# A change to a kernel

A Trainium2 kernel in raw Bass. Each change is traced through the code before it is run; then its result is given, and at the end why.

## The inputs

From the reference program:

~~~python
kernel_name = 'mk_sandwich_d2_jaxref_r8_7b5e5b'
~~~

The reference program's inputs, by name, type and shape:

~~~text
L0_attn_x: float32 [8, 256, 128]
L0_attn_w_qkv: float32 [384, 128]
L0_attn_w_out: float32 [128, 128]
L0_attn_b_out: float32 [128]
L0_attn_norm_g: float32 [1, 16, 1, 1]
L0_attn_norm_b: float32 [1, 16, 1, 1]
L0_ffn_Wqkv: float32 [6, 128, 3072]
L0_ffn_q_scale: float32 [6, 64]
L0_ffn_k_scale: float32 [6, 64]
L0_ffn_Wo: float32 [6, 1024, 128]
L0_ffn_ln_g: float32 [6, 128]
L0_ffn_ln_b: float32 [6, 128]
L0_ffn_W1: float32 [6, 128, 682]
L0_ffn_b1: float32 [6, 682]
L0_ffn_W2: float32 [6, 341, 128]
L0_ffn_b2: float32 [6, 128]
L1_attn_Wq: float32 [128, 128]
L1_attn_Wk: float32 [128, 128]
L1_attn_Wv: float32 [128, 128]
L1_attn_Wo: float32 [128, 128]
L1_attn_rel_emb: float32 [32, 16]
L1_ffn_gate_w: float32 [128, 8]
L1_ffn_gate_b: float32 [8]
L1_ffn_w1: float32 [8, 128, 512]
L1_ffn_b1: float32 [8, 512]
L1_ffn_w2: float32 [8, 512, 128]
L1_ffn_b2: float32 [8, 128]
~~~

## The kernel

This version passes the check below. Parts that the changes do not touch are left out, as marked.

~~~python
from contextlib import ExitStack
import concourse.bass as bass
from concourse import mybir
from concourse.alu_op_type import AluOpType as ALU
ACT = mybir.ActivationFunctionType
F32 = mybir.dt.float32
BF16 = mybir.dt.bfloat16
AX = mybir.AxisListType.X
P = 128
B, S, DIM, H = 8, 256, 128, 16
TOK = B * S
DEPTH = 6
ITEMS = DEPTH * B
DH = 64
PAIRS = H // 2
WIN = 32
NW = S // WIN
FF = int(DIM * 4 * 2 / 3)
FFR = FF - 2 * P
HD = DIM // H
NE, EF = 8, 512
# ... lines 22 to 28 stand in the diff
    COL[_name] = (NCONST, NCONST + _width)
    NCONST += _width
EARLY = COL["rot"][0]
LN_S1 = 0
LN_S2 = LN_S1 + 3 * (B // 2)
# ... lines 34 to 37 left out
def unit_b(j):
    return LN_S1 + (3 * j + 2 if j < B // 2 - 1 else 3 * j + 1)
# ... lines 40 to 48 stand in the diff
        eng.wait_ge(s, value)
def build(nc, a, out):
    ctx = ExitStack()
    with ctx:
        def sb(name, shape, dt=F32):
            return ctx.enter_context(nc.sbuf_tensor(name, shape, dt))
        def sem(name):
            return ctx.enter_context(nc.semaphore(name))
        bank = [ctx.enter_context(nc.psum_tensor(f"bank{i}", [P, 512], F32)) for i in range(5)]
        obank = ctx.enter_context(nc.psum_tensor("obank", [P, 2, 512], F32))
        lnbank = ctx.enter_context(nc.psum_tensor("lnbank", [P, 512], F32))
        vbank = lnbank
        cst = sb("cst", [P, NCONST])
        cbf = sb("cbf", [P, P + 2 * 512], BF16)
        def const(name):
            return cst[:, COL[name][0]:COL[name][1]]
        ident, onesm, blk = const("ident"), const("onesm"), const("blk")
        ident_bf = cbf[:, 0:P]
# ... lines 67 to 73 stand in the diff
        lnt = sb("lnt", [P, 512])
        lnv = sb("lnv", [P, 4])
        lnr = sb("lnr", [P, 4])
        wqk = sb("wqk", [P, 2 * H * DH])
        wv = sb("wv", [P, H * DH])
        wo = sb("wo", [P, PAIRS, DIM])
        w1 = sb("w1", [P, 2 * FF])
        w2 = sb("w2", [P, 3, DIM])
        lng = sb("lng", [P, DEPTH])
        lnb = sb("lnb", [P, DEPTH])
        b2c = sb("b2c", [P, DEPTH])
        b1a = sb("b1a", [P, 3, DEPTH])
# ... lines 86 to 102 stand in the diff
        mx = sb("mx", [P, 2, PAIRS])
        sh = sb("sh", [P, 2, 512])
        px = sb("px", [P, 2, 512])
        pT = sb("pT", [P, 2, 512])
        rd = sb("rd", [P, 2, PAIRS])
        ao = sb("ao", [P, 2, 512])
        aoT = sb("aoT", [P, PAIRS, S])
        ge = sb("ge", [P, 3, S])
        hT = sb("hT", [P, 3, S])
        vflat = vp[:, :, :, :].rearrange("p w q n -> p (w q n)")
# ... lines 113 to 119 stand in the diff
        s1nr, s1qg, s1o, s1y = (aoTf[:, 512 * i:512 * i + 512] for i in range(4))
        s1kv = rotf[:, 1024:2048].rearrange("p (i n) -> p i n", i=4)
        s1bd = rotf[:, 2048:2560].rearrange("p (c n) -> p c n", c=4)
        s1bv = rotf[:, 2560:2562]
# ... lines 124 to 162 left out
        ysq = sh[:, 1, :]
        yn = px[:, 0, :]
# ... lines 165 to 171 stand in the diff
        stored = sem("stored")
        vp_cleared = sem("vp_cleared")
        cleared, tab_done, masks_cast = sem("cleared"), sem("tab_done"), sem("masks_cast")
        ln_mean, ln_d, ln_sq, ln_var, ln_eps, ln_rstd, ln_wide, ln_done = (
            sem("ln_" + n) for n in ("mean", "d", "sq", "var", "eps", "rstd", "wide", "done"))
        s1 = {n: sem("s1_" + n) for n in ("wt", "wts", "xt", "x", "qkv", "sb", "g", "bd", "u", "pr", "n2",
                                          "n2m", "nr", "rn", "qg", "o", "os", "y", "ys", "x1")}
        z_ready = sem("z_ready")
# ... lines 180 to 188 stand in the diff
        o_full, rd_done, ao_done = sem("o_full"), sem("rd_done"), sem("ao_done")
        z1_done, xf_ready, ffn_in = sem("z1_done"), sem("xf_ready"), sem("ffn_in")
        ge_done, h_done = sem("ge_done"), sem("h_done")
        s3 = {n: sem("s3_" + n) for n in ("w", "proj", "part", "qk", "qm", "v", "full", "add", "mx", "px", "pn", "rdn",
                                          "ptf", "pts", "pv", "ot", "y", "ys", "u", "ub")}
        x2_ready, x3_ready = sem("x2_ready"), sem("x3_ready")
        s4 = {n: sem("s4_" + n) for n in ("gate", "xc", "xt", "xts", "d", "ex", "hf", "relu", "of", "ofr", "om", "acc",
# ... lines 196 to 202 left out
        def _(sp):
# ... lines 204 to 208 left out
            for col, name in enumerate(("L0_attn_norm_g", "L0_attn_norm_b")):
                per_head = a[name].rearrange("o h c d -> h (o c d)")
                sp.dma_start(nrm[:, col:col + 1], bass.AP(per_head.tensor, 0, [[1, H], [0, HD], [1, 1]])).then_inc(ld_s1, 16)
            sp.dma_start(relv[:, :], a["L1_attn_rel_emb"]).then_inc(ld_const, 16)
            sp.dma_start(work[:, 2], a["window_masks"].rearrange("p (r n) -> p r n", r=2)).then_inc(ld_tables, 16)
            sp.dma_start(cst[:, EARLY:], a["consts"][:, EARLY:]).then_inc(ld_tables, 16)
# ... lines 215 to 224 stand in the diff
                sp.dma_start(wo[:, :, :], a["L0_ffn_Wo"][l].rearrange("(c p) n -> p c n", p=P)).then_inc(ld_o, 16)
            def load_w1(l):
                sp.dma_start(w1[:, :], a["L0_ffn_W1"][l]).then_inc(ld_w1, 16)
# ... lines 228 to 235 stand in the diff
            load_w1(0)
            load_w2(0)
            for t, name in ((lng, "L0_ffn_ln_g"), (lnb, "L0_ffn_ln_b"), (b2c, "L0_ffn_b2")):
                sp.dma_start(t[:, :], a[name].rearrange("l p -> p l"), allow_slow_non_contiguous=True).then_inc(ld_vec, 16)
            for half, t in ((0, b1a), (1, b1g)):
                for c in range(3):
                    n = P if c < 2 else FFR
                    lo = half * FF + c * P
                    sp.dma_start(t[0:n, c, :], a["L0_ffn_b1"][:, lo:lo + n].rearrange("l p -> p l"), allow_slow_non_contiguous=True).then_inc(ld_vec, 16)
# ... lines 245 to 252 left out
            def load_xs(t, b, odd):
                wait(sp, z_ready, t + 1)
# ... lines 255 to 294 stand in the diff
                layer(l, False, False)
            layer(DEPTH - 1, False, True)
            sp.wait_ge(p_full, 8 * ITEMS)
# ... lines 298 to 300 left out
            src = a["L1_attn_Wo"].rearrange("(g j d) n -> j d g n", g=4, j=4)
# ... lines 302 to 314 left out
        def _(pe):
            def ln_mean_pe(src, w, u, b=lnbank):
                wait(pe, ln_done, u)
                nc.tensor.matmul(b[:, 0:w], onesm, src, start=True, stop=True).then_inc(ln_mean, 1)
            def ln_var_pe(w, u, b=lnbank):
                pe.wait_ge(ln_sq, u + 1)
                for i in range(w // P):
                    mm = nc.tensor.matmul(b[:, 2 * i:2 * i + 2], lnsq[:, i * P:i * P + P], onesm[:, 0:2], start=True, stop=True)
                mm.then_inc(ln_var, 1)
            def ln_wide_pe(w, u, b=lnbank):
                pe.wait_ge(ln_rstd, u + 1)
                for i in range(w // P):
                    mm = nc.tensor.matmul(b[:, i * P:i * P + P], lnr[:, i:i + 1].broadcast_to([P, P]), ident,
                                          start=True, stop=True)
                mm.then_inc(ln_wide, 1)
# ... lines 330 to 388 left out
                    nc.tensor.matmul(obank[:, 1, :], blk, s1pr, start=True, stop=True).then_inc(s1["n2"], 1)
# ... lines 390 to 400 left out
            for j in range(B // 2 + 1):
                for slot in range(9):
                    if j < B // 2:
# ... lines 404 to 427 stand in the diff
            def values(i, w, odd):
                if w == 0:
                    pe.wait_ge(ld_v, (i // B) * 16 + 16)
                wait(pe, v_done, 8 * i + 2 * w)
                for o in range(2):
                    mm = nc.tensor.matmul(vbank[64 * o:64 * o + 64, :], xs[:, odd, (2 * w + 1) * WIN:(2 * w + 3) * WIN],
# ... lines 434 to 446 stand in the diff
                        lo = r * P + w * WIN
                        keys = kT[:, 4 * g + q, :, lo:lo + 2 * WIN].rearrange("p o (s j) -> p o s j", s=2)
                        mm = nc.tensor.matmul(s[WIN * w:WIN * w + WIN, q * P:q * P + P], qT[:, 4 * g + q, lo:lo + WIN],
                                              keys if w % 2 else keys[:, :, ::-1, :], start=False, stop=True,
                                              skip_group_check=True)
                mm.then_inc(sc_full, 1)
            def turn_probs(i, k):
                pe.wait_ge(px_done, 4 * i + k + 1)
                wait(pe, pt_done, 8 * i + PT_PROBS[k])
                for q in range(4):
                    mm = nc.tensor.transpose(bank[4][:, q * P:q * P + P], px[:, k % 2, q * P:q * P + P], ident)
                mm.then_inc(pt_full, 1)
            def weigh(i, k):
# ... lines 460 to 464 left out
                for q in range(4):
                    for w in range(4):
                        mm = nc.tensor.matmul(obank[WIN * w:WIN * w + WIN, q // 2, (q % 2) * VB:(q % 2) * VB + VB],
                                              pT[:, k % 2, q * P + w * WIN:q * P + w * WIN + WIN],
                                              vp[:, 4 * r + w, 4 * g + q, :], start=True, stop=True)
                mm.then_inc(o_full, 1)
            def turn_out(i, k):
                pe.wait_ge(ao_done, 4 * i + k + 1)
                pe.wait_ge(pt_done, 8 * i + PT_OUT[k])
# ... lines 474 to 559 stand in the diff
            step(2, 0, True, True, True, False)
# ... lines 561 to 709 left out
        def _(act):
            def ln_sq_act(w, u):
                act.wait_ge(ln_d, u + 1)
                nc.scalar.activation(lnsq[:, 0:w], lnd[:, 0:w], ACT.Square).then_inc(ln_sq, 1)
# ... lines 714 to 724 left out
            def attend1(j, slot):
# ... lines 726 to 734 left out
                if slot == 5:
                    act.wait_ge(s1["o"], j + 1)
                    for bb in range(2):
                        last = nc.scalar.activation(s1o[:, bb * 256:bb * 256 + 256], obank[:, 0, bb * 256:bb * 256 + 256],
                                                    ACT.Identity, bias=s1bv[:, bb:bb + 1], scale=nrm[:, 0:1])
                    last.then_inc(s1["os"], 1)
# ... lines 741 to 745 left out
            for j in range(B // 2 + 1):
                for slot in range(9):
# ... lines 748 to 772 stand in the diff
                    last = nc.scalar.copy(qT[:, pairs, r * P:r * P + P], src)
                else:
                    lo = WIN + r * P
                    nc.scalar.copy(kT[0:64, pairs, 0, lo:lo + P], src[0:64])
                    last = nc.scalar.copy(kT[64:P, pairs, 1, lo:lo + P], src[64:P])
                last.then_inc(t_done, 1)
            def exps(i, k):
                act.wait_ge(sh_done, 4 * i + k + 1)
                wait(act, pt_full, 8 * i + (PT_PROBS[k - 2] + 1 if k >= 2 else PT_PROBS[k + 2] - 7))
                nc.scalar.activation(px[:, k % 2, :], sh[:, k % 2, :], ACT.Exp).then_inc(px_done, 1)
            def take_probs(i, k):
                act.wait_ge(pt_full, 8 * i + PT_PROBS[k] + 1)
                wait(act, o_full, 4 * i + k - 1)
                nc.scalar.copy(pT[:, k % 2, :], bank[4][:, :]).then_inc(pt_done, 1)
            def take_out(i, k):
                r, g = k // 2, k % 2
                act.wait_ge(pt_full, 8 * i + PT_OUT[k] + 1)
                if k == 0:
                    wait(act, po_full, i)
                nc.scalar.copy(aoT[:, 4 * g:4 * g + 4, r * P:r * P + P],
                               bank[4][:, :].rearrange("p (a n) -> p a n", a=4)).then_inc(pt_done, 1)
# ... lines 794 to 840 stand in the diff
            step(1, 1, True, True, False, False)
# ... lines 842 to 929 left out
        def _(dve):
            tt, red = nc.vector.tensor_tensor, nc.vector.tensor_reduce
            def ln_d_dve(src, w, u, b=lnbank):
                dve.wait_ge(ln_mean, u + 1)
                tt(lnd[:, 0:w], src, b[:, 0:w], ALU.subtract).then_inc(ln_d, 1)
            def ln_eps_dve(w, u, b=lnbank):
                dve.wait_ge(ln_var, u + 1)
                nc.vector.tensor_scalar(lnv[:, 0:w // P], b[:, 0:2 * (w // P)].rearrange("p (i o) -> p i o", o=2)[:, :, 0],
                                        1e-5, None, ALU.add).then_inc(ln_eps, 1)
            def ln_out_dve(dst, w, u, b=lnbank):
                dve.wait_ge(ln_wide, u + 1)
                tt(dst, lnd[:, 0:w], b[:, 0:w], ALU.mult).then_inc(ln_done, 1)
# ... lines 942 to 989 left out
                    nc.vector.tensor_scalar(s1n2, obank[:, 1, :], 1e-24, None, ALU.max).then_inc(s1["n2m"], 1)
# ... lines 991 to 1006 left out
            nc.vector.tensor_copy(maskv, work[:, 2]).then_inc(masks_cast, 1)
            dve.wait_ge(ld_vec, 16 * 11)
            rotc = const("rot").rearrange("p (k r d) -> p k r d", k=4, r=2)
            for k in range(2):
                scale = scales[:, k, :, :]
                tt(tab[:, :, 2 * k, :, :], rotc[:, 2 * k].unsqueeze(1).broadcast_to([P, DEPTH, 2, DH]),
# ... lines 1013 to 1044 stand in the diff
                wait(dve, px_done, 4 * i + k - 1)
                tt(heads(sh[:, k % 2, :]), heads(bank[b][:, :]), mx[:, k % 2, :].unsqueeze(2).broadcast_to([P, PAIRS, DH]),
                   ALU.subtract).then_inc(sh_done, 1)
            def divide_out(i, k):
                b = k % 2
                dve.wait_ge(o_full, 4 * i + k + 1)
                o = obank[:, :, 0:2 * VB].rearrange("p c (h n) -> p c h n", n=DH + 1)
                nc.vector.reciprocal(rd[:, b, :].rearrange("p (c h) -> p c h", c=2), o[:, :, :, DH]).then_inc(rd_done, 1)
                dve.wait_ge(rd_done, 4 * i + k + 1)
                wait(dve, pt_full, 8 * i + (PT_OUT[k - 2] + 1 if k >= 2 else PT_OUT[k + 2] - 7))
                tt(ao[:, b, :].rearrange("p (c h n) -> p c h n", c=2, h=4), o[:, :, :, 0:DH],
                   rd[:, b, :].rearrange("p (c h) -> p c h", c=2).unsqueeze(3).broadcast_to([P, 2, 4, DH]),
                   ALU.mult).then_inc(ao_done, 1)
            def add_attention(i):
                dve.wait_ge(po_full, i + 1)
                z = Z[:, i % B, :]
# ... lines 1061 to 1111 stand in the diff
            step(3, 1, True, True, True)
            with dve.Fori(4, ITEMS - 1, 2) as t:
# ... lines 1114 to 1277 left out
        @block.gpsimd
        def _(pool):
# ... lines 1280 to 1312 stand in the diff
            step(3, 1, True, True, True)
            with pool.Fori(4, ITEMS - 1, 2) as t:
# ... lines 1315 to 1323 left out
            for k in (0, 2):
                src = s3w[:, k * P:k * P + P].rearrange("p (h o d) -> p h o d", o=2, d=HD // 2)
                dst = s3w[:, k * P + P:k * P + 2 * P].rearrange("p (h o d) -> p h o d", o=2, d=HD // 2)
                nc.gpsimd.tensor_scalar(dst[:, :, 0, :], src[:, :, 1, :], -1.0, None, ALU.mult)
                last = nc.gpsimd.tensor_copy(dst[:, :, 1, :], src[:, :, 0, :])
# ... lines 1329 to 1373 left out
def constants():
# ... lines 1375 to 1383 left out
    half = np.arange(0, DH, 2, dtype=f)
# ... lines 1385 to 1390 left out
    scale = base[None, :] ** power[:, None]
    scale = np.concatenate([scale, scale], -1).astype(f)
    sign = np.where(np.arange(DH) < DH // 2, -1.0, 1.0).astype(f)
    cos, sin = np.cos(freqs), np.sin(freqs)
    inv = f(1.0) / scale
    rot = np.stack([cos * scale * f(8), sin * scale * sign * f(8), cos * inv, sin * inv * sign])
# ... lines 1397 to 1400 left out
    cos, sin, down = np.cos(emb), np.sin(emb), f(1.0 / math.sqrt(HD))
# ... lines 1402 to 1407 left out
    c["onehot"][bucket, np.arange(384)] = 1.0
    c["onehot"][:, dist < 0] = 0.0
    c["neg"] = np.tile(np.where(dist < 0, -1e9, 0.0).astype(f), (P, 1))
    e = np.arange(NE)
# ... lines 1412 to 1418 stand in the diff
    def own_first(m):
        return np.concatenate([m[:, WIN:], m[:, :WIN]], 1)
    tile = np.tile(np.concatenate([own_first(hidden), hidden] * 2, 0), (1, PAIRS))
    first = tile.copy()
    first[0:WIN] = np.tile(own_first(np.where(key < 0, -1e30, hidden)), (1, PAIRS))
# ... lines 1424 to 1444 left out
~~~

## The check

Each version is built for the chip and then run in the instruction-level simulator with its race detector on. The run must end, and the outputs must be finite and agree with the reference within bounds. A version can fail by a data race, a semaphore race, a deadlock, NaN or inf, wrong values, a read of memory that it has not written, or a refusal by the build. The simulator fills memory that was never written with NaN and refuses most reads of bytes that still belong to an earlier tile.

## Change 1, to the kernel above

~~~diff
--- before.py
+++ after.py
@@ -22,7 +22,7 @@
 VB = 2 * (DH + 1)
 KW = WIN + S
 WIDTHS = [("ident", P), ("onesm", P), ("blk", P), ("headm", H), ("onehot", 384), ("neg", 384), ("ones", WIN),
-          ("mhalf", PAIRS), ("rot", 4 * 2 * DH), ("rope", 4 * S), ("lower", NE * NE), ("upper", NE * NE)]
+          ("mhalf", H), ("rot", 4 * 2 * DH), ("rope", 4 * S), ("lower", NE * NE), ("upper", NE * NE)]
 COL = {}
 NCONST = 0
 for _name, _width in WIDTHS:
@@ -40,9 +40,9 @@
 JOBS = [job for n in range(0, H, 4)
         for job in ((0, range(n, n + 4)), (1, range(n, n + 2)), (1, range(n + 2, n + 4)))]
 NJ = len(JOBS)
-SC_BANK = (3, 2, 2, 3)
-PT_PROBS = (0, 1, 4, 5)
-PT_OUT = (2, 3, 6, 7)
+LAG = 4
+PT_PROBS = (0, 2, 4, 6)
+PT_OUT = (1, 3, 5, 7)
 GATE_OPS, TAIL_OPS = 13, 6
 def wait(eng, s, value):
     if not isinstance(value, int) or value > 0:
@@ -67,7 +67,8 @@
         maskv = cbf[:, P:].rearrange("p (r n) -> p r n", r=2)
         X = sb("X", [P, B, S])
         Z = sb("Z", [P, B, S])
-        work = sb("work", [P, 4, 2, 512])
+        qk = sb("qk", [P, 16, 512])
+        work = qk[:, 8:16, :].rearrange("p (k a) n -> p k a n", k=4)
         xin = work[:, 0:2].rearrange("p k a (i m) -> p (k a i) m", m=DIM)
         lnd = sb("lnd", [P, 512])
         lnsq = sb("lnsq", [P, 512])
@@ -86,17 +87,15 @@
         b1g = sb("b1g", [P, 3, DEPTH])
         scales = sb("scales", [P, 2, DEPTH, DH])
         tab = sb("tab", [P, DEPTH, 4, 2, DH])
-        touch = sb("touch", [P, 8])
         xs = sb("xs", [P, 2, KW])
         xf = sb("xf", [P, S])
-        sq = work[:, 0]
-        n2 = sb("n2", [P, 2, PAIRS])
-        n2m = sb("n2m", [P, 2, PAIRS])
-        rn = sb("rn", [P, 2, PAIRS])
+        n2 = sb("n2", [P, 2, H])
+        n2m = sb("n2m", [P, 2, H])
+        rn = sb("rn", [P, 2, H])
         qn = work[:, 1]
         t1 = work[:, 2]
         t2 = work[:, 3]
-        rot = sb("rot", [P, 8, 512])
+        rot = qk[:, 0:8, :]
         qT = sb("qT", [P, PAIRS, S])
         kT = sb("kT", [P, PAIRS, 2, KW])
         vp = sb("vp", [P, NW, PAIRS, VB])
@@ -113,7 +112,11 @@
         qTf = qT[:, :, :].rearrange("p a t -> p (a t)")
         aoTf = aoT[:, :, :].rearrange("p a t -> p (a t)")
         kTf = kT[:, :, :, :].rearrange("p a b t -> p (a b t)")
-        rotf = rot[:, :, :].rearrange("p c n -> p (c n)")
+        rotf = rot.rearrange("p c n -> p (c n)")
+        def square_of(c):
+            return 8 + 2 * ((c // 2) % 2) + c % 2
+        def swapped_of(c):
+            return 12 + 2 * ((c // 2) % 2) + c % 2
         w1raw = rotf[:, 0:512].rearrange("p (c m) -> p c m", c=4)
         w1t = rotf[:, 512:1024]
         s1xn, s1q, s1pr, s1n2 = (qTf[:, 512 * i:512 * i + 512] for i in range(4))
@@ -165,7 +168,8 @@
         outs = px[:, 1, :]
         ld_tables = sem("ld_tables")
         ld_const, ld_x, ld_s1, ld_vec = sem("ld_const"), sem("ld_x"), sem("ld_s1"), sem("ld_vec")
-        ld_q, ld_k, ld_v = sem("ld_q"), sem("ld_k"), sem("ld_v")
+        ld_qk = [[sem(f"ld_{n}{half}") for half in range(2)] for n in "qk"]
+        ld_v = sem("ld_v")
         ld_o, ld_w1, ld_w2 = sem("ld_o"), sem("ld_w1"), sem("ld_w2")
         ld_s3, ld_s4, ld_gate = sem("ld_s3"), sem("ld_s4"), sem("ld_gate")
         rel_in = sem("rel_in")
@@ -180,9 +184,9 @@
         xs_ready = sem("xs_ready")
         p_full, v_full, t_full = sem("p_full"), sem("v_full"), sem("t_full")
         v_even = [sem("v_even0"), sem("v_even1")]
-        raw_done, v_done, t_done = sem("raw_done"), sem("v_done"), sem("t_done")
+        v_done, t_done = sem("v_done"), sem("t_done")
         sq_done, n2_done, n2_raw, rn_done = sem("sq_done"), sem("n2_done"), sem("n2_raw"), sem("rn_done")
-        qn_done, t1_done, t2_done, rot_done = sem("qn_done"), sem("t1_done"), sem("t2_done"), sem("rot_done")
+        parts_done, sum_done, rot_done = sem("parts_done"), sem("sum_done"), sem("rot_done")
         sc_full, po_full, hd_full, ct_full = sem("sc_full"), sem("po_full"), sem("hd_full"), sem("ct_full")
         mx_done, sh_done, px_done = sem("mx_done"), sem("sh_done"), sem("px_done")
         pt_full, pt_done = sem("pt_full"), sem("pt_done")
@@ -215,10 +219,9 @@
             for k, name in enumerate(("L0_ffn_q_scale", "L0_ffn_k_scale")):
                 sp.dma_start(scales[:, k, :, :].rearrange("p l d -> p (l d)"),
                              a[name].rearrange("l d -> (l d)").partition_broadcast(P)).then_inc(ld_vec, 16)
-            def load_q(l):
-                sp.dma_start(wqk[:, 0:H * DH], a["L0_ffn_Wqkv"][l, :, 0:H * DH]).then_inc(ld_q, 16)
-            def load_k(l):
-                sp.dma_start(wqk[:, H * DH:2 * H * DH], a["L0_ffn_Wqkv"][l, :, H * DH:2 * H * DH]).then_inc(ld_k, 16)
+            def load_qk(l, kind, half):
+                lo = kind * H * DH + half * 512
+                sp.dma_start(wqk[:, lo:lo + 512], a["L0_ffn_Wqkv"][l, :, lo:lo + 512]).then_inc(ld_qk[kind][half], 16)
             def load_v(l):
                 sp.dma_start(wv[:, :], a["L0_ffn_Wqkv"][l, :, 2 * H * DH:3 * H * DH]).then_inc(ld_v, 16)
             def load_o(l):
@@ -228,8 +231,9 @@
             def load_w2(l):
                 sp.dma_start(w2[:, 0:2, :], a["L0_ffn_W2"][l, 0:2 * P, :].rearrange("(c p) n -> p c n", p=P)).then_inc(ld_w2, 16)
                 sp.dma_start(w2[0:FFR, 2, :], a["L0_ffn_W2"][l, 2 * P:FF, :]).then_inc(ld_w2, 16)
-            load_q(0)
-            load_k(0)
+            for half in range(2):
+                for kind in range(2):
+                    load_qk(0, kind, half)
             load_v(0)
             sp.wait_ge(cleared, 1)
             load_o(0)
@@ -255,40 +259,48 @@
                 wait(sp, v_full, 4 * t - 4)
                 sp.dma_start(xs[0:64, odd, WIN:KW], Z[0:64, b, :]).then_inc(xs_ready, 16)
                 sp.dma_start(xs[64:P, odd, WIN + 1:KW], Z[64:P, b, 0:S - 1]).then_inc(xs_ready, 16)
-            def spread_values(t, j):
-                sp.wait_ge(v_done, 8 * t + 2 * j + 2)
-                for slot, w in ((0, 2 * j), (1, 2 * j + 2)):
-                    for o in range(2):
-                        if w < NW:
-                            rows = slice(64 * o + WIN * slot, 64 * o + WIN * slot + WIN)
-                            sp.dma_start(vp[rows, w].rearrange("p q n -> p (q n)"),
-                                         vp[rows, 2 * j + 1].rearrange("p q n -> p (q n)")).then_inc(v_even[w // 4], 16)
+            def spread_values(t, j, slot):
+                w = 2 * j + 2 * slot
+                for o in range(2):
+                    rows = slice(64 * o + WIN * slot, 64 * o + WIN * slot + WIN)
+                    sp.dma_start(vp[rows, w].rearrange("p q n -> p (q n)"),
+                                 vp[rows, 2 * j + 1].rearrange("p q n -> p (q n)")).then_inc(v_even[w // 4], 16)
             def layer(l, first, last):
                 for n in range(B):
                     t = l * B + n
-                    spread_values(t, 0)
+                    sp.wait_ge(v_done, 8 * t + 2)
+                    spread_values(t, 0, 0)
+                    spread_values(t, 0, 1)
                     if n == B - 1 and not last:
-                        sp.wait_ge(p_full, 8 * t + 6)
-                        load_q(l + 1)
+                        for kind in range(2):
+                            sp.wait_ge(p_full, 8 * t + 5 + kind)
+                            load_qk(l + 1, kind, 0)
                     if n < B - 1 or not last:
                         load_xs(t + 1, (n + 1) % B, (n + 1) % 2)
-                    spread_values(t, 1)
+                    sp.wait_ge(v_done, 8 * t + 4)
+                    spread_values(t, 1, 0)
+                    wait(sp, o_full, 4 * t)
+                    spread_values(t, 1, 1)
                     if n == B - 1 and not last:
-                        sp.wait_ge(p_full, 8 * t + 8)
-                        load_k(l + 1)
-                    if n == 0 and not first:
-                        sp.wait_ge(po_full, t)
-                        load_o(l)
+                        for kind in range(2):
+                            sp.wait_ge(p_full, 8 * t + 7 + kind)
+                            load_qk(l + 1, kind, 1)
                     if n == 1 and not first:
                         sp.wait_ge(hd_full, 3 * t - 3)
                         load_w1(l)
                         sp.wait_ge(ct_full, t - 1)
                         load_w2(l)
-                    spread_values(t, 2)
+                    sp.wait_ge(v_done, 8 * t + 6)
+                    spread_values(t, 2, 0)
+                    spread_values(t, 2, 1)
                     if n == B - 1 and not last:
                         sp.wait_ge(v_full, 4 * t + 4)
                         load_v(l + 1)
-                    spread_values(t, 3)
+                    if n == 0 and not first:
+                        sp.wait_ge(po_full, t)
+                        load_o(l)
+                    sp.wait_ge(v_done, 8 * t + 8)
+                    spread_values(t, 3, 0)
             load_xs(0, 0, 0)
             layer(0, True, False)
             with sp.Fori(1, DEPTH - 1) as l:
@@ -404,24 +416,23 @@
                         attend1(j, slot)
                     norm_units(j, slot)
             def projection(t, s, odd):
-                r, kind, half = s // 4, (s // 2) % 2, s % 2
+                r, half, kind = s // 4, (s // 2) % 2, s % 2
                 if s == 0:
                     pe.wait_ge(xs_ready, 32 * t + 32)
-                    pe.wait_ge(ld_q, (t // B) * 16 + 16)
-                if s == 2:
-                    pe.wait_ge(ld_k, (t // B) * 16 + 16)
-                wait(pe, t_done, 8 * t + s - 2)
-                if isinstance(t, int) and (t, s) == (0, 2):
-                    pe.wait_ge(raw_done, 1)
+                if s < 4:
+                    pe.wait_ge(ld_qk[kind][half], (t // B) * 16 + 16)
+                wait(pe, t_done, 8 * t + s - LAG)
+                if isinstance(t, int) and t == 0 and 2 <= s <= LAG:
+                    pe.wait_ge(parts_done, s - 1)
                 lo = kind * H * DH + half * 512
                 nc.tensor.matmul(bank[s % 2][:, :], xs[:, odd, WIN + r * P:WIN + r * P + P], wqk[:, lo:lo + 512],
                                  start=True, stop=True).then_inc(p_full, 1)
             def turn(i, c, s, last=False):
-                pe.wait_ge(rot_done, 8 * i + c + 1)
-                if last:
+                pe.wait_ge(rot_done, 4 * i + c // 2 + 1)
+                if last and s >= 1:
                     pe.wait_ge(t_done, 8 * i + c - 1)
                 else:
-                    pe.wait_ge(raw_done, 8 * i + c + 2)
+                    pe.wait_ge(parts_done, 8 * i + c + LAG)
                 for q in range(4):
                     mm = nc.tensor.transpose(bank[(s + 1) % 2][:, q * P:q * P + P], rot[:, c, q * P:q * P + P], ident)
                 mm.then_inc(t_full, 1)
@@ -434,13 +445,11 @@
                                           wv[:, :].rearrange("p (a o d) -> p o a d", o=2, d=DH)[:, o],
                                           start=True, stop=True)
                 mm.then_inc(v_full, 1)
-            def scores(i, k, *free):
+            def scores(i, k):
                 r, g = k // 2, k % 2
-                if g == 0:
-                    pe.wait_ge(t_done, 8 * i + 4 * r + 4)
-                for bank_free, count in free:
-                    wait(pe, bank_free, count)
-                s = bank[SC_BANK[k]]
+                pe.wait_ge(t_done, 8 * i + 2 * k + 2)
+                wait(pe, sh_done, 4 * i + k)
+                s = bank[3]
                 nc.tensor.matmul(s[:, :], ident_bf, maskv[:, r, :], start=True, stop=False, skip_group_check=True)
                 for q in range(4):
                     for w in range(4):
@@ -474,86 +483,68 @@
                 for q in range(4):
                     mm = nc.tensor.transpose(bank[4][:, q * P:q * P + P], ao[:, k % 2, q * P:q * P + P], ident)
                 mm.then_inc(pt_full, 1)
-            def project_out(i, part, next_scores):
-                if part == 0:
-                    pe.wait_ge(pt_done, 8 * i + 8)
-                    pe.wait_ge(ld_o, (i // B) * 16 + 16)
-                    if next_scores:
-                        pe.wait_ge(sh_done, 4 * i + 6)
-                for c in range(4 * part, 4 * part + 4):
+            def project_out(i):
+                pe.wait_ge(pt_done, 8 * i + 8)
+                pe.wait_ge(ld_o, (i // B) * 16 + 16)
+                pe.wait_ge(z_ready, B + i)
+                for c in range(PAIRS):
                     mm = nc.tensor.matmul(bank[2][:, 0:S], wo[:, c, :], aoT[:, c, :], start=(c == 0), stop=(c == PAIRS - 1))
-                if part == 1:
-                    mm.then_inc(po_full, 1)
-            def hidden(i, c, next_scores):
+                mm.then_inc(po_full, 1)
+            def hidden(i, c):
                 if c == 0:
                     pe.wait_ge(ffn_in, i + 1)
                     pe.wait_ge(ld_w1, (i // B) * 16 + 16)
-                if c == 2:
-                    pe.wait_ge(h_done, 3 * i + 1)
-                elif next_scores:
-                    pe.wait_ge(sh_done, 4 * i + 7 + c)
-                elif c == 1:
-                    pe.wait_ge(z_ready, B + i)
+                else:
+                    pe.wait_ge(h_done, 3 * i + c)
                 n = P if c < 2 else FFR
                 for half in range(2):
-                    mm = nc.tensor.matmul(bank[2 + c % 2][0:n, half * S:half * S + S], w1[:, half * FF + c * P:half * FF + c * P + n],
+                    mm = nc.tensor.matmul(bank[2][0:n, half * S:half * S + S], w1[:, half * FF + c * P:half * FF + c * P + n],
                                           lnt[:, S:2 * S], start=True, stop=True)
                 mm.then_inc(hd_full, 1)
-            def contract(i, next_scores):
+            def contract(i):
                 pe.wait_ge(h_done, 3 * i + 3)
                 pe.wait_ge(ld_w2, (i // B) * 32 + 32)
-                if next_scores:
-                    pe.wait_ge(sh_done, 4 * i + 9)
                 for c in range(3):
-                    mm = nc.tensor.matmul(bank[3][:, 0:S], w2[:, c, :], hT[:, c, :], start=(c == 0), stop=(c == 2))
+                    mm = nc.tensor.matmul(bank[2][:, 0:S], w2[:, c, :], hT[:, c, :], start=(c == 0), stop=(c == 2))
                 mm.then_inc(ct_full, 1)
             def step(t, odd, p0, p1, p2, p3=True):
                 i, f = t - 1, t - 2
                 for s in range(8):
                     if p0:
                         projection(t, s, odd)
-                    if s in (4, 5, 6) and p2:
-                        hidden(f, s - 4, p1)
-                    if s == 1 and p2:
-                        pe.wait_ge(xf_ready, f + 1)
-                        pe.wait_ge(z_ready, B + f)
-                        ln_mean_pe(xf[:, :], S, LN_S2 + f, bank[3])
-                    if s == 0 and p2:
-                        project_out(f, 1, p1)
-                    if s == 2 and p1:
-                        scores(i, 2, (sh_done, 4 * i + 2), (z1_done, i))
+                    if s in (0, 2, 4) and p1:
+                        scores(i, s // 2 + 1)
                     if s == 6 and p0:
-                        scores(t, 0, (sh_done, 4 * t), *([(h_done, 3 * f + 2)] if p2 else []))
-                    if s == 7 and p0:
-                        scores(t, 1, (sh_done, 4 * t - 1), *([(h_done, 3 * f + 3)] if p2 else []))
-                    if s >= 2 and p0:
-                        turn(t, s - 2, s)
-                    if s < 2 and p1:
-                        turn(i, s + 6, s, s == 1 and not p0)
-                    if s == 3 and p1:
-                        scores(i, 3, (ln_done, LN_S2 + i) if p2 else (sh_done, 4 * i + 1))
-                    if s == 5 and p0:
-                        values(t, 1, odd)
-                    if s in (0, 1, 4, 5) and p1:
-                        weigh(i, (0, 1, 0, 0, 2, 3)[s])
-                    if s in (0, 3, 4) and p1:
-                        turn_probs(i, (1, 0, 0, 2, 3)[s])
-                    if s in (1, 2, 5, 6) and p1:
-                        turn_out(i, (0, 0, 1, 0, 0, 2, 3)[s])
-                    if s == 1 and p2:
-                        ln_var_pe(S, LN_S2 + f, bank[3])
-                    if s == 7 and p2:
-                        contract(f, p0)
-                    if s in (3, 7) and p0:
+                        scores(t, 0)
+                    if s in (3, 5, 7) and p0:
                         values(t, s // 2 - 1, odd)
                     if s == 1 and p1:
                         values(i, 3, 1 - odd)
-                    if s == 2 and p2:
-                        ln_wide_pe(S, LN_S2 + f, bank[3])
+                    if s in (4, 5, 6) and p2:
+                        hidden(f, s - 4)
+                    if s == 7 and p2:
+                        contract(f)
+                    if s % 2 == 1 and p1:
+                        turn_out(i, s // 2)
+                    if s in (1, 3, 5) and p1:
+                        turn_probs(i, s // 2 + 1)
                     if s == 7 and p0:
                         turn_probs(t, 0)
-                    if s == 7 and p1:
-                        project_out(i, 0, p0)
+                    if s >= LAG and p0:
+                        turn(t, s - LAG, s)
+                    if s < LAG and p1:
+                        turn(i, s + 8 - LAG, s, not p0)
+                    if s % 2 == 0 and p1:
+                        weigh(i, s // 2)
+                    if s == 0 and p2:
+                        project_out(f)
+                    if s == 1 and p2:
+                        pe.wait_ge(xf_ready, f + 1)
+                        ln_mean_pe(xf[:, :], S, LN_S2 + f, bank[2])
+                    if s == 2 and p2:
+                        ln_var_pe(S, LN_S2 + f, bank[2])
+                    if s == 3 and p2:
+                        ln_wide_pe(S, LN_S2 + f, bank[2])
             pe.wait_ge(masks_cast, 1)
             step(0, 0, True, False, False, False)
             step(1, 1, True, True, False, False)
@@ -748,25 +739,23 @@
                     if j < B // 2:
                         attend1(j, slot)
                     norm_units(j, slot)
-            def take_raw(t, s):
+            def squares(t, s):
                 act.wait_ge(p_full, 8 * t + s + 1)
-                wait(act, n2_raw, 8 * t + s - 1)
-                nc.scalar.activation(sq[:, s % 2, :], bank[s % 2][:, :], ACT.Square).then_inc(sq_done, 1)
-                wait(act, t_full, 8 * t + s - 7)
-                nc.scalar.copy(rot[:, s, :], bank[s % 2][:, :]).then_inc(raw_done, 1)
-            def take_values(i, j, odd):
+                wait(act, n2_raw, 4 * t + s // 2 - 1)
+                nc.scalar.activation(qk[:, square_of(s), :], bank[s % 2][:, :], ACT.Square).then_inc(sq_done, 1)
+            def take_values(i, j):
                 act.wait_ge(v_full, 4 * i + j + 1)
-                if j < 2:
-                    wait(act, o_full, 4 * i - 2 + 2 * j)
-                src = vbank[64 * odd:64 * odd + 64, :].rearrange("p (a d) -> p a d", d=DH)
-                cols = slice(odd * (DH + 1), odd * (DH + 1) + DH)
-                lo = 64 * odd
-                nc.scalar.copy(vp[lo:lo + 64, 2 * j + 1, :, cols], src).then_inc(v_done, 1)
+                if j < 3:
+                    wait(act, o_full, 4 * i - 2 + j)
+                for o in (1, 0):
+                    lo = 64 * o
+                    src = vbank[lo:lo + 64, :].rearrange("p (a d) -> p a d", d=DH)
+                    cols = slice(o * (DH + 1), o * (DH + 1) + DH)
+                    nc.scalar.copy(vp[lo:lo + 64, 2 * j + 1, :, cols], src).then_inc(v_done, 1)
             def take_turned(i, c, s):
-                r, kind, half = c // 4, (c // 2) % 2, c % 2
+                r, half, kind = c // 4, (c // 2) % 2, c % 2
                 act.wait_ge(t_full, 8 * i + c + 1)
-                if c in (0, 2):
-                    wait(act, sc_full, 4 * i - 2 + c)
+                wait(act, sc_full, 4 * i + half - (3 if c in (0, 2) else 1))
                 src = bank[(s + 1) % 2][:, :].rearrange("p (a n) -> p a n", a=4)
                 pairs = slice(4 * half, 4 * half + 4)
                 if kind == 0:
@@ -794,47 +783,41 @@
             def gelu(i, c):
                 n = P if c < 2 else FFR
                 act.wait_ge(hd_full, 3 * i + c + 1)
-                nc.scalar.activation(ge[0:n, c, :], bank[2 + c % 2][0:n, S:2 * S], ACT.Gelu,
+                nc.scalar.activation(ge[0:n, c, :], bank[2][0:n, S:2 * S], ACT.Gelu,
                                      bias=b1g[0:n, c, bass.ds(i // B, 1)]).then_inc(ge_done, 1)
             def step(t, odd, p0, p1, p2, p3=True):
                 i, f = t - 1, t - 2
                 for s in range(8):
                     if p0:
-                        take_raw(t, s)
-                    if s == 3 and p1:
-                        exps(i, 2)
+                        squares(t, s)
+                    if s in (3, 5, 7) and p0:
+                        take_values(t, s // 2 - 1)
+                    if s == 1 and p1:
+                        take_values(i, 3)
+                    if s == 2 and p2:
+                        ln_sq_act(S, LN_S2 + f)
+                    if s in (5, 6) and p2:
+                        gelu(f, s - 4)
+                    if s % 2 == 1 and p1:
+                        take_out(i, s // 2)
+                    if s in (1, 3, 5) and p1:
+                        take_probs(i, s // 2 + 1)
                     if s == 7 and p0:
+                        take_probs(t, 0)
+                    if s >= LAG and p0:
+                        take_turned(t, s - LAG, s)
+                    if s < LAG and p1:
+                        take_turned(i, s + 8 - LAG, s)
+                    if s in (0, 2, 4) and p1:
+                        exps(i, s // 2 + 1)
+                    if s == 6 and p0:
                         exps(t, 0)
-                    if s >= 2 and p0:
-                        take_turned(t, s - 2, s)
-                    if s < 2 and p1:
-                        take_turned(i, s + 6, s)
-                    if s in (4, 5, 6) and p2:
-                        gelu(f, s - 4)
-                    if s == 0 and p2:
+                    if s == 1 and p2:
                         act.wait_ge(z1_done, f + 1)
                         nc.scalar.copy(xf[0:64, :], Z[0:64, f % B, :])
                         nc.scalar.copy(xf[64:P, 1:S], Z[64:P, f % B, 0:S - 1]).then_inc(xf_ready, 1)
-                    if s == 1 and p2:
-                        ln_sq_act(S, LN_S2 + f)
-                    if s in (4, 6) and p0:
-                        take_values(t, s // 2 - 2, 1)
-                    if s in (0, 2) and p1:
-                        take_values(i, s // 2 + 2, 1)
-                    if s in (0, 3, 4) and p1:
-                        take_probs(i, (1, 0, 0, 2, 3)[s])
-                    if s == 7 and p0:
-                        take_probs(t, 0)
-                    if s in (1, 2, 5, 6) and p1:
-                        take_out(i, (0, 0, 1, 0, 0, 2, 3)[s])
-                    if s == 3 and p1:
-                        exps(i, 3)
-                    if s == 7 and p0:
-                        exps(t, 1)
-                    if s in (3, 5, 7) and p0:
-                        take_values(t, s // 2 - 1, 0)
-                    if s == 1 and p1:
-                        take_values(i, 3, 0)
+                    if s == 4 and p2:
+                        gelu(f, 0)
             act.wait_ge(cleared, 1)
             act.wait_ge(ld_vec, 16 * 11)
             step(0, 0, True, False, False, False)
@@ -1013,32 +996,30 @@
                    scale.unsqueeze(2).broadcast_to([P, DEPTH, 2, DH]), ALU.mult)
                 for lo, other in ((0, DH // 2), (DH // 2, 0)):
                     last = tt(tab[:, :, 2 * k + 1, :, lo:lo + DH // 2],
-                              rotc[:, 2 * k + 1, :, lo:lo + DH // 2].unsqueeze(1).broadcast_to([P, DEPTH, 2, DH // 2]),
-                              scale[:, :, other:other + DH // 2].unsqueeze(2).broadcast_to([P, DEPTH, 2, DH // 2]), ALU.mult)
+                              rotc[:, 2 * k + 1, :, other:other + DH // 2].unsqueeze(1).broadcast_to([P, DEPTH, 2, DH // 2]),
+                              scale[:, :, lo:lo + DH // 2].unsqueeze(2).broadcast_to([P, DEPTH, 2, DH // 2]), ALU.mult)
             last.then_inc(tab_done, 1)
             dve.wait_ge(tab_done, 1)
             def heads(ap):
                 return ap.rearrange("p (h d) -> p h d", d=DH)
-            def norms(t, c):
+            def parts(t, c):
+                r, kind = c // 4, c % 2
                 dve.wait_ge(sq_done, 8 * t + c + 1)
-                red(n2[:, c % 2, :], heads(sq[:, c % 2, :]), AX, ALU.add).then_inc(n2_raw, 1)
-                dve.wait_ge(n2_raw, 8 * t + c + 1)
-                nc.vector.tensor_scalar(n2m[:, c % 2, :], n2[:, c % 2, :], 1e-24, None, ALU.max).then_inc(n2_done, 1)
-            def normalise(t, c):
-                r, kind = c // 4, (c // 2) % 2
-                dve.wait_ge(raw_done, 8 * t + c + 1)
-                dve.wait_ge(rn_done, 8 * t + c + 1)
-                tt(heads(qn[:, c % 2, :]), heads(rot[:, c, :]), rn[:, c % 2, :].unsqueeze(2).broadcast_to([P, PAIRS, DH]),
-                   ALU.mult).then_inc(qn_done, 1)
-                dve.wait_ge(qn_done, 8 * t + c + 1)
-                cos = tab[:, bass.ds(t // B, 1), 2 * kind, r, :].broadcast_to([P, PAIRS, DH])
-                tt(heads(t1[:, c % 2, :]), heads(qn[:, c % 2, :]), cos, ALU.mult).then_inc(t1_done, 1)
-            def rotated(t, c):
-                dve.wait_ge(t1_done, 8 * t + c + 1)
-                dve.wait_ge(t2_done, 8 * t + c + 1)
-                tt(rot[:, c, :], t1[:, c % 2, :], t2[:, c % 2, :], ALU.add).then_inc(rot_done, 1)
+                wait(dve, t_full, 8 * t + c - 7)
+                wait(dve, sum_done, 4 * t + c // 2 - 1)
+                both = slice(c, swapped_of(c) + 1, swapped_of(c) - c)
+                table = tab[:, bass.ds(t // B, 1), 2 * kind:2 * kind + 2, r, :].rearrange("p l o d -> p o l d")
+                tt(qk[:, both, :].rearrange("p o (h d) -> p o h d", d=DH),
+                   heads(bank[c % 2][:, :]).unsqueeze(1).broadcast_to([P, 2, PAIRS, DH]),
+                   table.broadcast_to([P, 2, PAIRS, DH]), ALU.mult).then_inc(parts_done, 1)
+            def norms(t, m):
+                lo = square_of(2 * m)
+                red(n2[:, m % 2, :], qk[:, lo:lo + 2, :].rearrange("p a (h d) -> p (a h) d", d=DH), AX, ALU.add).then_inc(n2_raw, 1)
+                dve.wait_ge(n2_raw, 4 * t + m + 1)
+                wait(dve, rn_done, 4 * t + m - 1)
+                nc.vector.tensor_scalar(n2m[:, m % 2, :], n2[:, m % 2, :], 1e-24, None, ALU.max).then_inc(n2_done, 1)
             def shift_scores(i, k):
-                b = SC_BANK[k]
+                b = 3
                 dve.wait_ge(sc_full, 4 * i + k + 1)
                 red(mx[:, k % 2, :], heads(bank[b][:, :]), AX, ALU.max).then_inc(mx_done, 1)
                 dve.wait_ge(mx_done, 4 * i + k + 1)
@@ -1061,51 +1042,45 @@
                 tt(z, z, bank[2][:, 0:S], ALU.add).then_inc(z1_done, 1)
             def scale_norm(i):
                 l = bass.ds(i // B, 1)
-                ln_out_dve(lnt[:, 0:S], S, LN_S2 + i, bank[3])
+                ln_out_dve(lnt[:, 0:S], S, LN_S2 + i, bank[2])
                 dve.wait_ge(ln_done, i + (LN_S2 + 1))
                 nc.vector.tensor_scalar(lnt[:, S:2 * S], lnt[:, 0:S], lng[:, l], lnb[:, l], ALU.mult, ALU.add).then_inc(ffn_in, 1)
             def gate(i, c):
                 l = bass.ds(i // B, 1)
                 n = P if c < 2 else FFR
                 dve.wait_ge(ge_done, 3 * i + c + 1)
-                nc.vector.scalar_tensor_tensor(out=hT[0:n, c, :], in0=bank[2 + c % 2][0:n, 0:S], scalar=b1a[0:n, c, l],
+                nc.vector.scalar_tensor_tensor(out=hT[0:n, c, :], in0=bank[2][0:n, 0:S], scalar=b1a[0:n, c, l],
                                                in1=ge[0:n, c, :], op0=ALU.add, op1=ALU.mult).then_inc(h_done, 1)
             def add_feed_forward(i):
                 dve.wait_ge(ct_full, i + 1)
                 z = Z[:, i % B, :]
-                nc.vector.scalar_tensor_tensor(out=z, in0=bank[3][:, 0:S], scalar=b2c[:, bass.ds(i // B, 1)], in1=z, op0=ALU.add,
+                nc.vector.scalar_tensor_tensor(out=z, in0=bank[2][:, 0:S], scalar=b2c[:, bass.ds(i // B, 1)], in1=z, op0=ALU.add,
                                                op1=ALU.add).then_inc(z_ready, 1)
             def step(t, odd, p0, p1, p2, p3=True):
                 i, f = t - 1, t - 2
                 for s in range(8):
+                    if s == 0 and p3:
+                        add_feed_forward(t - 3)
+                    if s == 1 and p2:
+                        add_attention(f)
+                    if s == 3 and p2:
+                        ln_eps_dve(S, LN_S2 + f, bank[2])
+                    if s == 4 and p2:
+                        scale_norm(f)
                     if s in (5, 6, 7) and p2:
                         gate(f, s - 5)
-                    if s == 1 and p2:
-                        ln_d_dve(xf[:, :], S, LN_S2 + f, bank[3])
+                    if p0:
+                        parts(t, s)
                     if s == 2 and p2:
-                        ln_eps_dve(S, LN_S2 + f, bank[3])
-                    if s >= 1 and p0:
-                        normalise(t, s - 1)
-                    if s == 0 and p1:
-                        normalise(i, 7)
-                    if s == 0 and p2:
-                        add_attention(f)
-                    if p0:
-                        norms(t, s)
-                    if s in (0, 1, 4, 5) and p1:
-                        divide_out(i, (0, 1, 0, 0, 2, 3)[s])
-                    if s in (2, 3) and p1:
-                        shift_scores(i, s)
-                    if s in (6, 7) and p0:
-                        shift_scores(t, s - 6)
-                    if s == 0 and p3:
-                        add_feed_forward(t - 3)
-                    if s >= 1 and p0:
-                        rotated(t, s - 1)
-                    if s == 0 and p1:
-                        rotated(i, 7)
-                    if s == 2 and p2:
-                        scale_norm(f)
+                        ln_d_dve(xf[:, :], S, LN_S2 + f, bank[2])
+                    if s in (0, 2, 4) and p1:
+                        shift_scores(i, s // 2 + 1)
+                    if s == 6 and p0:
+                        shift_scores(t, 0)
+                    if s % 2 == 1 and p0:
+                        norms(t, s // 2)
+                    if s % 2 == 0 and p1:
+                        divide_out(i, s // 2)
             step(0, 0, True, False, False, False)
             step(1, 1, True, True, False, False)
             step(2, 0, True, True, True, False)
@@ -1280,33 +1255,31 @@
             tt = nc.gpsimd.tensor_tensor
             nc.gpsimd.memset(vp[:, :, :, :], 0.0).then_inc(vp_cleared, 1)
             pool.wait_ge(ld_const, 32)
-            def inverse_norms(t, c):
-                pool.wait_ge(n2_done, 8 * t + c + 1)
-                tt(rn[:, c % 2, :], n2m[:, c % 2, :], const("mhalf"), ALU.pow).then_inc(rn_done, 1)
-            def sines(t, c):
-                r, kind = c // 4, (c // 2) % 2
-                pool.wait_ge(qn_done, 8 * t + c + 1)
-                tt(touch[:, c:c + 1], const("mhalf")[:, 0:1], const("mhalf")[:, 0:1], ALU.mult)
-                swapped = qn[:, c % 2, :].rearrange("p (h o d) -> p h o d", o=2, d=DH // 2)[:, :, ::-1, :]
-                sin = tab[:, bass.ds(t // B, 1), 2 * kind + 1, r, :].rearrange("p l (o d) -> p l o d", o=2)\
-                    .broadcast_to([P, PAIRS, 2, DH // 2])
-                tt(t2[:, c % 2, :].rearrange("p (h o d) -> p h o d", o=2, d=DH // 2), swapped, sin, ALU.mult).then_inc(t2_done, 1)
+            def rotate(t, m):
+                pair = rot[:, 2 * m:2 * m + 2, :]
+                lo = swapped_of(2 * m)
+                pool.wait_ge(parts_done, 8 * t + 2 * m + 2)
+                halves = "p a (h o d) -> p (a h) o d"
+                direct = pair.rearrange(halves, o=2, d=DH // 2)
+                swapped = qk[:, lo:lo + 2, :].rearrange(halves, o=2, d=DH // 2)[:, :, ::-1, :]
+                tt(direct, direct, swapped, ALU.add).then_inc(sum_done, 1)
+                pool.wait_ge(n2_done, 4 * t + m + 1)
+                tt(rn[:, m % 2, :], n2m[:, m % 2, :], const("mhalf"), ALU.pow).then_inc(rn_done, 1)
+                pool.wait_ge(sum_done, 4 * t + m + 1)
+                pool.wait_ge(rn_done, 4 * t + m + 1)
+                whole = pair.rearrange("p a (h d) -> p (a h) d", d=DH)
+                tt(whole, whole, rn[:, m % 2, :].unsqueeze(2).broadcast_to([P, H, DH]), ALU.mult).then_inc(rot_done, 1)
             def inverse_deviations(w, u):
                 pool.wait_ge(ln_eps, u + 1)
                 tt(lnr[:, 0:w // P], lnv[:, 0:w // P], const("mhalf")[:, 0:w // P], ALU.pow).then_inc(ln_rstd, 1)
             for u in range(LN_S1, LN_S2):
                 inverse_deviations(512, u)
-            pool.wait_ge(tab_done, 1)
             def step(t, odd, p0, p1, p2, p3=True):
-                for s in range(8):
-                    if s == 2 and p2:
+                for m in range(4):
+                    if p0:
+                        rotate(t, m)
+                    if m == 0 and p2:
                         inverse_deviations(S, t - 2 + LN_S2)
-                    if s >= 1 and p0:
-                        sines(t, s - 1)
-                    if s == 0 and p1:
-                        sines(t - 1, 7)
-                    if p0:
-                        inverse_norms(t, s)
             step(0, 0, True, False, False, False)
             step(1, 1, True, True, False, False)
             step(2, 0, True, True, True, False)
@@ -1412,7 +1385,7 @@
     c["lower"] = np.tile((e[None, :] < e[:, None]).astype(f).reshape(1, -1), (P, 1))
     c["upper"] = np.tile((e[None, :] > e[:, None]).astype(f).reshape(1, -1), (P, 1))
     c["ones"] = np.ones((P, WIN), f)
-    c["mhalf"] = np.full((P, PAIRS), -0.5, f)
+    c["mhalf"] = np.full((P, H), -0.5, f)
     packed = np.concatenate([c[n].astype(f) for n, _ in WIDTHS], 1)
     q, key = np.arange(WIN)[:, None], np.arange(2 * WIN)[None, :] - WIN
     hidden = np.where((key > q) | (key < q - WIN), -1e30, 0.0)
~~~

### Trace

1. Hunks in order.
 - `mhalf` widens from 8 to 16 columns; `LAG` is new; `PT_PROBS` and `PT_OUT` change; `SC_BANK` goes.
 - `qk` [P,16,512] replaces `work` (slots 8–15) and `rot` (slots 0–7); `touch` goes; `n2`, `n2m`, `rn` get H columns; `square_of` and `swapped_of` are added.
 - `ld_qk` has four semaphores; `parts_done` and `sum_done` replace `raw_done`, `qn_done`, `t1_done`, `t2_done`.
 - SP: half-width wqk loads, `spread_values` per slot, `load_o` moved.
 - PE: `projection` order, `turn`, `scores` on bank 3, `project_out`, `hidden`, `contract` and layer norm on bank 2, new `step`.
 - ACT: `squares`, `take_values` for both halves, new waits. DVE: sine table, `parts`, `norms`. Pool: `rotate`. Constants: `mhalf` width.

2. Space. `rot` plus `work` held 16 × 2048 bytes, and so does `qk`. `mhalf` adds 32 bytes and `touch` gives back 32. The three norm tiles add 3·2·8·4 = 192 bytes. Growth is small.

3. `parts` operands. For c=0, `slice(0, 13, 12)` names slots 0 and 12; for c=4, 4 and 12; for c=7, 7 and 15. That is always two slots, within 16. The output is [P,2,8,64], the bank is broadcast to it with step 0, and the table becomes [P,2,1,64] before its broadcast. Three free dimensions and one PSUM input: legal, since the Trainium skill allows VectorE at most one PSUM tensor input.

4. Arithmetic. Formerly out[lo] = q[other]·rotc[lo]·scale[other]. Now q·sin is formed first and halves are reversed in `rotate`, so sin[other] must equal rotc[lo]·scale[other]. The new table stores rotc[other]·scale[lo] at lo, the same thing. The norm is a per-head factor, so multiplying after the rotation is equivalent. `kind = c % 2` agrees in `projection`, `parts` and `take_turned`.

5. Slot reuse. Swapped slots repeat after two pairs: `parts` waits `sum_done` 4t+c//2-1, so c=4 needs 4t+1, pair 0 summed. Squares repeat likewise: `n2_raw` 4t+s//2-1. `rot[c]` is rewritten after `t_full` 8t+c-7, exactly the previous item's turn c. `n2m` waits `rn_done`, and `rn` is both written and read by Pool on the same partitions. Its same-engine reads after writes have waits on `sum_done` and `rn_done`.

6. Banks 0 and 1. Do ACT and DVE collide there? `parts` waits `sq_done`, so ACT has left the bank. Trip t=0: projection 2, 3, 4 wait `parts_done` 1, 2, 3; turn 0 at s=4 writes bank 1 after `parts_done` 4; projection 5 waits `t_done` 1. Middle: turn(i,s+4) waits 8i+s+8 = 8t+s, meaning parts(t,s-1). Last: s=0 waits 8i+8; s=1 has c=5 on bank 0 and waits `t_done` 8i+4, the take of c=3. Each occupant leaves first.

7. Scores. k needs turns 2k and 2k+1; `t_done` 8i+2k+2 covers both. Bank 3 waits `sh_done` 4i+k. Overwriting qT at c=0 waits `sc_full` 4i-3, c=2 waits 4i-2. The r=0 keys are also read by k=2 and 3; c=1 waits 4i-1 and c=3 waits 4i. c=4 to 7 wait 4i-1 or 4i. All readers are covered.

8. Bank 4 order. PE runs probs0 at s=7, then out0, probs1, out1, probs2, out2, probs3, out3. Numbers 0 to 7 match the two tuples, and ACT takes in the same order. `exps` with k=1 waits 8i-1, the turn of probs 3 of item i-1.

9. Bank 2 chain. `project_out` waits `z_ready` B+f, set by add_feed_forward(f-1) at DVE s=0. ln_mean waits `xf_ready`, which follows `z1_done`, so losing the separate `z_ready` wait exposes nothing. ln_var follows ln_sq, after ln_d read the bank; ln_wide follows `ln_rstd`; hidden(0) follows `ffn_in`; hidden(1) and (2) wait `h_done`; contract waits the third gate. gate waits `ge_done`, so ACT and DVE never share the bank.

10. Could the in-order queues lock? At s=1 DVE waits for `po_full`, and PE's s=0 needs only DVE s=0 work. Pool waits for `ln_eps` after rotate(t,0); DVE reaches it at s=3 needing only sum_done 4t before that. hidden(f,1) at s=5 needs gate(f,0), first in DVE's s=5, whose gelu ended ACT's s=4. scores(t,0) at s=6 needs take_turned(t,1) from s=5, whose `sc_full` 4t-1 came at s=2. turn_probs(t,0) at s=7 needs exps(t,0) from s=6. No cycle appears.

11. Values. take_values j=0, 1, 2 waits `o_full` 4i-2, 4i-1, 4i. Window 3 is also a DMA source for window 4, counted in `v_even[1]`, which explains 4i-1 for j=1: weigh(i-1,2) has passed. The lines of `weigh` that wait are left out. spread(t,1,1) writes window 4 after `wait(sp, o_full, 4 * t)`, so the earlier item's readers are done and its increment cannot serve that item's wait. v_done still counts 8 per item.

12. SP. Reloads wait `p_full` 8t+5, 8t+6, 8t+7, 8t+8, the last projection of each quarter. `load_o` waits `po_full` t, now at PE step t+1, s=0; that needs xs_ready and windows 0–3, all issued earlier on SP. spread(t,3,0) then serves weigh(t,2) at s=4. load_w1 needs hidden(t-2,2) at s=6 of step t, also reachable.

13. Early aliases. Squares at slots 10 and 11 overwrite `xin`, and `parts` overwrites `w1raw`; both follow `p_full`, after all earlier PE work in order. Slot 5 holds `s1bv`, read by ACT before its own squares. The mask in slots 12–13 is read by DVE's copy before DVE's `parts`. Users of `mhalf` other than `rotate` and `inverse_deviations` sit in lines left out and are not judged.

14. No fault was found. The riskiest new access is DVE's reading of banks 0 and 1 for `parts` between ACT squares and PE turns; `pe.wait_ge(parts_done, 8 * i + c + LAG)` with `sq_done` closes it. The forecast is a pass, with residual risk in the dense slot ordering and hidden lines.

Verdict before the run: it passes the check (chance of passing: 80 in 100).

### Result

The version passed the check. It also gave the right result on a Trainium2 chip.

## Why change 1 passed

A near version failed with a data race:

~~~text
PsumBankConflict: PSUM bank conflict (core 0): PE WRITE(bank1) and the earlier DVE READ(bank1) both use PSUM bank 1, partitions 0-31, and nothing orders them: the earlier instruction is DVE instruction #105 and engine PE is only synchronized with DVE instructions through #104.
Prior Instruction I-7179 : DVE TensorTensor wait:S[sum_done]>=3 out=[dt.float32@qk_set+512:[[8192, 128], [6144, 2], [1, 512]]] in=[dt.float32@bank1_set:[[512, 128], [0, 2], [1, 512]], dt.float32@tab_set+256:[[3072, 128], [128, 2], [0, 8], [1, 64]]] op=AluOpType.mult  update:S[parts_done]++1
[cut]
~~~

From that version to this one:

~~~diff
--- before.py
+++ after.py
@@ -433,5 +433,5 @@
                     pe.wait_ge(t_done, 8 * i + c - 1)
                 else:
-                    pe.wait_ge(parts_done, 8 * i + min(c + LAG, 8))
+                    pe.wait_ge(parts_done, 8 * i + c + LAG)
                 for q in range(4):
                     mm = nc.tensor.transpose(bank[(s + 1) % 2][:, q * P:q * P + P], rot[:, c, q * P:q * P + P], ident)
~~~

The easiest place to break is a turn of the old item writing the bank that DVE's `parts` still reads for the new one. `turn(i, c, s)` writes `bank[(s + 1) % 2]` at c = s+4, and `pe.wait_ge(parts_done, 8 * i + c + LAG)` then asks for 8t+s, the count that `parts(t, s-1)` reaches.

The near version capped this with `min(c + LAG, 8)`. For c=6 of item 0 the wait is 8 instead of 10. The message's DVE read fits `parts(1, 1)`: `sum_done` >= 3, bank1, table offset 256 (kind 1, r 0), output slots 1 and 13. It makes the tenth increment. The PE instruction is not named; it is likely `turn(0, 6, 2)` writing bank 1.

For c=5 the cap also drops a count. There `turn_out(0, 0)`, issued before it in the same s=1, waits `ao_done`, which DVE raises after `parts(1, 0)`; that is likely the ordering through #104.

The rule comes from the message: two engines in one bank need an order. The PSUM page of the Trainium skill says that two engines that access one bank and quadrant at the same time collide.

The trace in hindsight. The forecast was right. Step 6 decided it: "turn(i,s+4) waits 8i+s+8 = 8t+s, meaning parts(t,s-1)" recounts correctly, and the near version breaks exactly that wait.

Step 10 has false words: "needing only sum_done 4t before that". By s=3 DVE also waits in `norms(t, 0)` for `rn_done` 4t-1. Pool raised that during the previous item, so no cycle follows.

The clean simulator run settles the doubts over deadlock and races for this version, and the chip run its result there. Steps 11 and 13 leaned on lines left out: the waits in `weigh` and other users of `mhalf`.

To carry over. When software-pipelined items alternate over two PSUM banks, work out for each writer at the item boundary which read of the next item holds its bank, and check that the semaphore count reaches that read rather than stopping at the old item's total.
